# ScalarE schedule of the feed-forward squaring: the last hidden piece of each row tile carried into the following slot

A Trainium2 kernel in raw Bass, reviewed for correctness before it was run.

## The reference

~~~python
import numpy as np
import jax
import jax.numpy as jnp
def _softmax(x, axis=-1):
    return jax.nn.softmax(x, axis=axis)
def _gelu(x):
    return jax.nn.gelu(x, approximate=True)
def _silu(x):
    return jax.nn.silu(x)
def _sigmoid(x):
    return jax.nn.sigmoid(x)
def _layernorm(x, axis=-1, eps=1e-05):
    m = jnp.mean(x, axis=axis, keepdims=True)
    v = jnp.var(x, axis=axis, keepdims=True)
    return (x - m) / jnp.sqrt(v + eps)
def _scatter_add(tgt, idx, src, axis=0):
    return tgt.at[idx].add(src)
def _segment_sum(src, seg, n):
    return jax.ops.segment_sum(src, seg, n)
kernel_name = 'mk_flamingo_gated_d1_seqx_r4_356c52'
def setup_inputs(seed: int=0):
    np.random.seed(seed)
    _w = jnp.asarray
    def _rec_inputs():
        import jax
        import jax.numpy as jnp
        _rk = jax.random.key(seed)
        x = -0.000125 + 0.9999 * jax.random.normal(jax.random.fold_in(_rk, 1), (32, 128, 512), jnp.float32)
        _lenS = 128 - jax.random.randint(jax.random.fold_in(_rk, 7), (32,), 0, max(1, 128 // 4) + 1, jnp.int32)
        _lenS2 = 128 - jax.random.randint(jax.random.fold_in(_rk, 8), (32,), 0, max(1, 128 // 4) + 1, jnp.int32)
        _ctx_2048P = jax.random.normal(jax.random.fold_in(_rk, 11), (32, 16, 512), jnp.float32)
        _ctx_2048c = jax.random.dirichlet(jax.random.fold_in(_rk, 511), 0.3 * jnp.ones((16,), jnp.float32), (32, 128))
        _ctx_2048t = jnp.einsum('bsk,bkd->bsd', _ctx_2048c, _ctx_2048P)
        _ctx_2048t = _ctx_2048t * jax.lax.rsqrt(jnp.mean(jnp.square(_ctx_2048t)) + 1e-12) * 0.953939
        ctx_2048 = 1.72703e-05 + 1.00003 * (_ctx_2048t + 0.3 * jax.random.normal(jax.random.fold_in(_rk, 611), (32, 128, 512), jnp.float32))
        _g = jax.random.normal(jax.random.fold_in(_rk, 9001), (2, 1), jnp.float32)
        _g = jnp.sign(_g) * jnp.maximum(jnp.abs(_g), 1.0) + (_g == 0) * 1.0
        g_xattn = _g[0]
        g_ffn = _g[1]
        return (x, ctx_2048, g_xattn, g_ffn)
    x, ctx_2048, g_xattn, g_ffn = _rec_inputs()
    def _L0_xattn_setup():
        import jax, jax.numpy as jnp
        import numpy as np
        DIM = 512
        NH = 16
        HD = DIM // NH
        EPS = 1e-06
        IMG_LEN = 257
        def rms_norm(x, w, eps=EPS):
            xf = x.astype(jnp.float32)
            y = xf * jax.lax.rsqrt(jnp.mean(xf * xf, axis=-1, keepdims=True) + eps)
            return y.astype(x.dtype) * w
        def linear(x, w, b):
            return jnp.einsum('blc,oc->blo', x, w) + b
        def attention(q, k, v):
            scale = 1.0 / jnp.sqrt(jnp.asarray(HD, q.dtype))
            scores = jnp.einsum('bqhd,bkhd->bhqk', q, k) * scale
            probs = jax.nn.softmax(scores, axis=-1)
            return jnp.einsum('bhqk,bkhd->bqhd', probs, v)
        key = jax.random.key(seed)
        ks = jax.random.split(key, 12)
        B, L = (2, 2048)
        s = 0.02
        inp = {'x': jax.random.normal(ks[0], (B, L, DIM), jnp.float32), 'context': jax.random.normal(ks[1], (B, 769, DIM), jnp.float32), 'q_w': jax.random.normal(ks[2], (DIM, DIM), jnp.float32) * s, 'q_b': jnp.zeros((DIM,), jnp.float32), 'k_w': jax.random.normal(ks[3], (DIM, DIM), jnp.float32) * s, 'k_b': jnp.zeros((DIM,), jnp.float32), 'v_w': jax.random.normal(ks[4], (DIM, DIM), jnp.float32) * s, 'v_b': jnp.zeros((DIM,), jnp.float32), 'k_img_w': jax.random.normal(ks[5], (DIM, DIM), jnp.float32) * s, 'k_img_b': jnp.zeros((DIM,), jnp.float32), 'v_img_w': jax.random.normal(ks[6], (DIM, DIM), jnp.float32) * s, 'v_img_b': jnp.zeros((DIM,), jnp.float32), 'o_w': jax.random.normal(ks[7], (DIM, DIM), jnp.float32) * s, 'o_b': jnp.zeros((DIM,), jnp.float32), 'norm_q_w': jnp.ones((DIM,), jnp.float32), 'norm_k_w': jnp.ones((DIM,), jnp.float32), 'norm_k_img_w': jnp.ones((DIM,), jnp.float32)}
        return inp
    _L0_xattn_all = _L0_xattn_setup()
    _L0_xattn_in = {k: v for k, v in _L0_xattn_all.items() if k in ('q_w', 'q_b', 'k_w', 'k_b', 'v_w', 'v_b', 'k_img_w', 'k_img_b', 'v_img_w', 'v_img_b', 'o_w', 'o_b', 'norm_q_w', 'norm_k_w', 'norm_k_img_w')}
    del _L0_xattn_all
    def _L0_ffn_setup():
        import jax, jax.numpy as jnp
        import numpy as np
        DIM = 512
        HIDDEN = 2048
        GROUP = 64
        def _ternary_weight(w, group_size):
            wb = w.astype(jnp.bfloat16)
            wg = wb.reshape(-1, group_size)
            scale = jnp.clip(jnp.mean(jnp.abs(wg), axis=-1, keepdims=True), 1e-08, None)
            q = jnp.clip(jnp.round(wg / scale), -1.0, 1.0)
            qs = (q * scale).reshape(w.shape).astype(w.dtype)
            return w + jax.lax.stop_gradient(qs - w)
        def _rms_norm(x):
            eps = jnp.asarray(jnp.finfo(x.dtype).eps, x.dtype)
            ms = jnp.mean(jnp.square(x), axis=-1, keepdims=True)
            return x * jax.lax.rsqrt(ms + eps)
        key = jax.random.key(seed)
        k_x, k_fc, k_proj = jax.random.split(key, 3)
        x = jax.random.normal(k_x, (4, 1024, DIM), dtype=jnp.float32)
        W_fc = jax.random.normal(k_fc, (HIDDEN, DIM), dtype=jnp.float32) / np.sqrt(DIM)
        W_proj = jax.random.normal(k_proj, (DIM, HIDDEN), dtype=jnp.float32) / np.sqrt(HIDDEN)
        return {'x': x, 'W_fc': W_fc, 'W_proj': W_proj}
    _L0_ffn_all = _L0_ffn_setup()
    _L0_ffn_in = {k: v for k, v in _L0_ffn_all.items() if k in ('W_fc', 'W_proj')}
    del _L0_ffn_all
    return {'x': x, 'ctx_2048': ctx_2048, 'g_xattn': g_xattn, 'g_ffn': g_ffn, 'L0_xattn_q_w': _L0_xattn_in['q_w'], 'L0_xattn_q_b': _L0_xattn_in['q_b'], 'L0_xattn_k_w': _L0_xattn_in['k_w'], 'L0_xattn_k_b': _L0_xattn_in['k_b'], 'L0_xattn_v_w': _L0_xattn_in['v_w'], 'L0_xattn_v_b': _L0_xattn_in['v_b'], 'L0_xattn_k_img_w': _L0_xattn_in['k_img_w'], 'L0_xattn_k_img_b': _L0_xattn_in['k_img_b'], 'L0_xattn_v_img_w': _L0_xattn_in['v_img_w'], 'L0_xattn_v_img_b': _L0_xattn_in['v_img_b'], 'L0_xattn_o_w': _L0_xattn_in['o_w'], 'L0_xattn_o_b': _L0_xattn_in['o_b'], 'L0_xattn_norm_q_w': _L0_xattn_in['norm_q_w'], 'L0_xattn_norm_k_w': _L0_xattn_in['norm_k_w'], 'L0_xattn_norm_k_img_w': _L0_xattn_in['norm_k_img_w'], 'L0_ffn_W_fc': _L0_ffn_in['W_fc'], 'L0_ffn_W_proj': _L0_ffn_in['W_proj']}
def reference(x, ctx_2048, g_xattn, g_ffn, L0_xattn_q_w, L0_xattn_q_b, L0_xattn_k_w, L0_xattn_k_b, L0_xattn_v_w, L0_xattn_v_b, L0_xattn_k_img_w, L0_xattn_k_img_b, L0_xattn_v_img_w, L0_xattn_v_img_b, L0_xattn_o_w, L0_xattn_o_b, L0_xattn_norm_q_w, L0_xattn_norm_k_w, L0_xattn_norm_k_img_w, L0_ffn_W_fc, L0_ffn_W_proj):
    import jax
    import jax.numpy as jnp
    def _L0_xattn_ref(x, context, q_w, q_b, k_w, k_b, v_w, v_b, k_img_w, k_img_b, v_img_w, v_img_b, o_w, o_b, norm_q_w, norm_k_w, norm_k_img_w):
        import jax, jax.numpy as jnp
        import numpy as np
        DIM = 512
        NH = 16
        HD = DIM // NH
        EPS = 1e-06
        IMG_LEN = 257
        def rms_norm(x, w, eps=EPS):
            xf = x.astype(jnp.float32)
            y = xf * jax.lax.rsqrt(jnp.mean(xf * xf, axis=-1, keepdims=True) + eps)
            return y.astype(x.dtype) * w
        def linear(x, w, b):
            return jnp.einsum('blc,oc->blo', x, w) + b
        def attention(q, k, v):
            scale = 1.0 / jnp.sqrt(jnp.asarray(HD, q.dtype))
            scores = jnp.einsum('bqhd,bkhd->bhqk', q, k) * scale
            probs = jax.nn.softmax(scores, axis=-1)
            return jnp.einsum('bhqk,bkhd->bqhd', probs, v)
        B, L, _ = x.shape
        ctx_img = context[:, :IMG_LEN]
        ctx_txt = context[:, IMG_LEN:]
        q = rms_norm(linear(x, q_w, q_b), norm_q_w).reshape(B, L, NH, HD)
        k = rms_norm(linear(ctx_txt, k_w, k_b), norm_k_w).reshape(B, -1, NH, HD)
        v = linear(ctx_txt, v_w, v_b).reshape(B, -1, NH, HD)
        k_img = rms_norm(linear(ctx_img, k_img_w, k_img_b), norm_k_img_w).reshape(B, -1, NH, HD)
        v_img = linear(ctx_img, v_img_w, v_img_b).reshape(B, -1, NH, HD)
        img_x = attention(q, k_img, v_img)
        txt_x = attention(q, k, v)
        out = (txt_x + img_x).reshape(B, L, DIM)
        return linear(out, o_w, o_b)
    def _L0_ffn_ref(x, W_fc, W_proj):
        import jax, jax.numpy as jnp
        import numpy as np
        DIM = 512
        HIDDEN = 2048
        GROUP = 64
        def _ternary_weight(w, group_size):
            wb = w.astype(jnp.bfloat16)
            wg = wb.reshape(-1, group_size)
            scale = jnp.clip(jnp.mean(jnp.abs(wg), axis=-1, keepdims=True), 1e-08, None)
            q = jnp.clip(jnp.round(wg / scale), -1.0, 1.0)
            qs = (q * scale).reshape(w.shape).astype(w.dtype)
            return w + jax.lax.stop_gradient(qs - w)
        def _rms_norm(x):
            eps = jnp.asarray(jnp.finfo(x.dtype).eps, x.dtype)
            ms = jnp.mean(jnp.square(x), axis=-1, keepdims=True)
            return x * jax.lax.rsqrt(ms + eps)
        w1 = _ternary_weight(W_fc, GROUP)
        h = jnp.einsum('bsd,hd->bsh', x, w1)
        h = jnp.square(jax.nn.relu(h))
        hn = _rms_norm(h)
        w2 = _ternary_weight(W_proj, GROUP)
        return jnp.einsum('bsh,dh->bsd', hn, w2)
    x = x + jnp.tanh(g_xattn[0]) * _L0_xattn_ref(_layernorm(x, axis=-1), ctx_2048, L0_xattn_q_w, L0_xattn_q_b, L0_xattn_k_w, L0_xattn_k_b, L0_xattn_v_w, L0_xattn_v_b, L0_xattn_k_img_w, L0_xattn_k_img_b, L0_xattn_v_img_w, L0_xattn_v_img_b, L0_xattn_o_w, L0_xattn_o_b, L0_xattn_norm_q_w, L0_xattn_norm_k_w, L0_xattn_norm_k_img_w)
    x = x + jnp.tanh(g_ffn[0]) * _L0_ffn_ref(_layernorm(x, axis=-1), L0_ffn_W_fc, L0_ffn_W_proj)
    return x
_drawn_inputs = setup_inputs
def setup_inputs(seed=0):
    import zlib
    import numpy as np
    out = dict(_drawn_inputs(seed))
    spreads = {'L0_xattn_q_b': (0.0, 0.1),
     'L0_xattn_k_b': (0.0, 0.1),
     'L0_xattn_v_b': (0.0, 0.1),
     'L0_xattn_k_img_b': (0.0, 0.1),
     'L0_xattn_v_img_b': (0.0, 0.1),
     'L0_xattn_o_b': (0.0, 0.1),
     'L0_xattn_norm_q_w': (1.0, 0.2),
     'L0_xattn_norm_k_w': (1.0, 0.2),
     'L0_xattn_norm_k_img_w': (1.0, 0.2)}
    factors = {}
    for name, (base, spread) in spreads.items():
        noise = np.random.default_rng([zlib.crc32(name.encode()), seed]).standard_normal(out[name].shape)
        drawn = base * np.exp(spread * noise) if base else spread * noise
        out[name] = jnp.asarray(drawn.astype(out[name].dtype))
    for name, factor in factors.items():
        out[name] = (out[name] * factor).astype(out[name].dtype)
    return out
~~~

## The kernel before

This version passed the check below.

Parts that the change does not touch are left out, as marked.

~~~python
from contextlib import ExitStack
import concourse.bass as bass
from concourse import mybir
F32 = mybir.dt.float32
F16 = mybir.dt.float16
BF16 = mybir.dt.bfloat16
ALU = mybir.AluOpType
ACT = mybir.ActivationFunctionType
AX = mybir.AxisListType
P = 128
LN_EPS = 1e-5
QK_EPS = 1e-6
FFN_EPS = 2.0 ** -23
TINY = 1e-30
GROUP = 64
TERNARY_CLIP = 1.001171767711639404296875e-08
X_SCALE = 2.0 ** 10
W_MAX = 2.0 ** 10
W_SUM = 2.0 ** 15
C_MAX = 2.0 ** 14
QK_SCALE = 2.0 ** 10
V_SCALE = 2.0 ** -18
LOG_P_SCALE = 9.70406052783923
R_MAX = 181.0
def gated_cross_attention_kernel(nc, x, ctx_t, gains, wq_t, wk_t, wv_t, wo_t, q_b, k_b, o_b, norm_q, norm_k, v_b,
                                 w_fc_t, w_proj_t, out):
    NT = x.shape[0]
    D = x.shape[2]
    C = D // P
    HID = w_fc_t.shape[2]
    M = HID // P
    HD = 32
    H = D // HD
    J = 4
    NG = NT // J
    R = 2 * P
    UP = 4
    LAG = 4
    NU = HID * D // (P * 512)
    HALVES = 11
    TD = 3
    TABS = 4
    TAHEAD = 3
    PR = 3
    assert C == 4 and M == 4 * UP and H == 16 and NT % J == 0
    stack = ExitStack()
    with stack:
        def sb(name, shape, dt=F32):
            return stack.enter_context(nc.sbuf_tensor(name, shape, dt))
        def sem(name):
            return stack.enter_context(nc.semaphore(name))
        def sems(name, n):
            return [sem(f"{name}{i}") for i in range(n)]
        score_ps = [stack.enter_context(nc.psum_tensor(f"score_ps{i}", [P, 512], F32)) for i in range(4)]
        k_ps, q_ps, v_ps = score_ps[0:3]
        up_pair = stack.enter_context(nc.psum_tensor("up_pair", [P, 1024], F32))
        up_ps, up_b = up_pair[:, 0:512], up_pair[:, 512:1024]
        mix_ps, tr_a = (stack.enter_context(nc.psum_tensor(n, [P, 512], F32)) for n in ("mix_ps", "tr_a"))
# ... lines 59 to 513 left out
                pe.wait_ge(plo_ready, 4 * t + 3)
                project(v_ps, ct_hi, ct_lo, 2, v_done)
            def next_context(t):
                pe.wait_ge(attn_ready, 2 * t + 2)
                pe.wait_ge(ctx_part_ready, t + 3)
                spread(tr_a, ctx_part[:, :], ctx_spread, ident_b)
            def warm(n, t=0):
                pe.wait_ge(w_hi_ready, 1)
                need(pe, attn_ready, 2 * t - 1)
                for _ in range(n):
                    nc.tensor.matmul(mix_ps[:, 0:384], group_mean[:, :], warm_rows, start=True, stop=True)
            def first_slot():
                scores(0)
                ternary_pair(1)
                warm(3)
                warm(4)
                warm(6)
                next_keys(0)
                next_queries(0)
                values(0)
                next_values(0)
                next_context(0)
                ternary_pair(2)
            def early_slot(t):
                p = 4 * t - 1
                scores(t)
                ternary_pair(p)
                if t == 1:
                    warm(5, t)
                    warm(5, t)
                if t == 1:
                    warm(4, t)
                ternary_pair(p + 1)
                project_out(t - 1)
                if t == 2:
                    spread_fc_top()
                next_keys(t)
                next_queries(t)
                values(t)
                next_values(t)
                next_context(t)
                if t == 2:
                    warm(5, 3)
                ternary_pair(p + 2)
                ternary_pair(p + 3)
            def middle_slot(t):
                s = t - 1
                n = 2 * HALVES + 6 * (t - 3)
                scores(t)
                ternary_half(n)
                warm(6, t)
                warm(6, t)
                warm(4, t)
                project_out(s)
                ternary_half(n + 1)
                next_keys(t)
                ffn_up(0, s, 0, up_ps, 1)
                ternary_half(n + 2)
                next_queries(t)
                values(t)
                ffn_up(0, s, 1, up_ps, 1)
                ternary_half(n + 3)
                next_values(t)
                next_context(t)
                ffn_up(0, s, 2, up_ps, 1)
                if s == 2:
                    ternary_half(n + 4)
                else:
                    ffn_down(0, range(0, 4), mix_ps)
                ffn_up(0, s, 3, up_ps, 1)
                if s == 2:
                    ternary_half(n + 5)
            def slot(t):
                s = t - 1
                g, j = s // J, s % J
                more = not last_slot(t)
                scores(t)
                ffn_down(s - LAG, range(4, 12), mix_ps)
                ffn_down(s - LAG, range(12, 15), mix_ps)
                ffn_down(s - LAG, range(15, 16), mix_ps)
                if s % 2 == 0:
                    square_sums(s - LAG)
                project_out(s)
                if more:
                    next_keys(t)
                ffn_up(g, j, 0, up_b)
                if more:
                    next_queries(t)
                else:
                    ffn_up(g, j, 1, up_ps)
                values(t)
                if more:
                    ffn_up(g, j, 1, up_ps)
                    next_values(t)
                if t + 2 < NT:
                    next_context(t)
                ffn_up(g, j, 2, up_b)
                if more:
                    ffn_up(g, j, 3, up_ps)
                ffn_down(s + 1 - LAG, range(0, 4 if more else 16), mix_ps)
                if not more:
                    project_out(t)
                    ffn_up(g, j, 3, up_ps)
            def closing_slot():
                g, j = NG - 1, J - 1
                ffn_up(g, j, 0, up_b)
                ffn_up(g, j, 1, up_ps)
                ffn_down(NT - LAG, range(0, 4), k_ps)
                ffn_up(g, j, 2, up_b)
                ffn_down(NT - LAG, range(4, 8), k_ps)
                ffn_up(g, j, 3, up_ps)
            def last_piece(n):
                ffn_up(NG, n // UP, n % UP, score_ps[1 + n % 3], 3)
            spread_context(0, up_b)
            first_rows()
            spread_weight(0, up_b)
            spread_weight(1, up_b)
            project_first(q_ps, xt_hi, xhi_ready, xt_lo, xlo_ready, 0, q_done)
            spread_weight(2, up_b)
            project_first(k_ps, ct_hi, chi_ready, ct_lo, clo_ready, 1, k_done)
            constant_row()
            project_first(v_ps, ct_hi, chi_ready, ct_lo, clo_ready, 2, v_done)
            spread_weight(3, up_ps)
            spread_context(1, up_ps[:, P:2 * P])
            ternary_pair(0)
            first_slot()
            for t in range(1, 3):
                early_slot(t)
            for t in range(3, J + 1):
                middle_slot(t)
            for t in range(J + 1, NT):
                slot(t)
            closing_slot()
            last_piece(0)
            ffn_down(NT - LAG, range(8, 12), k_ps)
            last_piece(1)
            ffn_down(NT - LAG, range(12, 16), k_ps)
            square_sums(NT - LAG)
            pe.wait_ge(x1_ready, NT)
            for n in range(2, 6):
                last_piece(n)
                ffn_down(NT - 3, range(4 * n - 8, 4 * n - 4), tr_a)
            last_piece(6)
            last_piece(7)
            pe.wait_ge(out_ready, NT - LAG)
            ffn_down(NT - 2, range(0, 16), mix_ps)
            square_sums(NT - 2)
            pe.wait_ge(out_ready, NT - 2)
            ffn_down(NT - 1, range(0, 16), tr_a)
        @block.scalar
        def _(act):
            def copy_hi(dst, src, done, scale=1.0):
                nc.scalar.activation(dst, src, ACT.Copy, scale=scale).then_inc(done, 1)
            def x_hi_first():
                act.wait_ge(xt_done, 1)
                copy_hi(xt_hi, tr_a[:, :], xhi_ready)
            def x_hi(t):
                act.wait_ge(xn_ready, t + 1)
                need(act, xt_in, 16 * (t - 1))
                copy_hi(x_rows[:, 0, :], xn[:, :], xhi_ready)
            def q_hi(t):
                act.wait_ge(qrms_ready, t + 1)
                need(act, qt_in, 16 * t)
                nc.scalar.activation(q_rows[:, 0, :], q_raw[:, :], ACT.Identity, scale=q_rms[:, :]).then_inc(qhi_ready, 1)
            def k_hi(t):
                act.wait_ge(kw_ready, t + 1)
                act.wait_ge(krms_ready, t + 1)
                need(act, kt_in, 16 * t)
                nc.scalar.activation(k_rows[:, 0, :], k_weighted[:, :], ACT.Identity,
                                     scale=k_rms[:, :]).then_inc(khi_ready, 1)
            def context_hi(t, par):
                act.wait_ge(ctx_scale_ready, t + 1)
                need(act, v_done, t)
                nc.scalar.activation(ct_hi[:, :], ctx_sb[par][:, :], ACT.Identity,
                                     scale=ctx_scale[:, :]).then_inc(chi_ready, 1)
            def square_sum(t, raw, raw_ready, total, done, other, others):
                act.wait_ge(raw_ready, t + 1)
                need(act, done, t)
                need(act, other, others)
                nc.scalar.activation(square_out[:, :], raw[:, :], ACT.Square,
                                     accum_out=total[:, :]).then_inc(done, 1)
            def v_hi_of(t):
                act.wait_ge(v_done, t + 1)
                need(act, pv_done, 4 * t)
                copy_hi(v_hi[:, :, 0:HD], v_ps[:, :].rearrange("p (h d) -> p h d", d=HD), vhi_ready, V_SCALE)
            def relu(g, j, f, src):
                k = piece(J * g + j, f)
                if k == 0:
                    act.wait_ge(ffn_consts, 1)
                act.wait_ge(up_done, k + 1)
                need(act, hlo_ready, k - 2)
                need(act, hh_ready, k - 2)
                nc.scalar.activation(h_sb[k % 3][:, :], src[:, :], ACT.Relu, scale=relu_scale[:, :]).then_inc(relu_ready, 1)
            def halves(g, j, f):
                k, n = piece(J * g + j, f), UP * (j % 2) + f
                act.wait_ge(relu_ready, k + 1)
                nc.scalar.activation(ht_hi[(j // 2 + 1) % 2][:, n * 512:(n + 1) * 512], h_sb[k % 3][:, :],
                                     ACT.Square).then_inc(hhi_ready, 1)
                act.wait_ge(hhi_ready, k + 1)
                nc.scalar.activation(h_sb[k % 3][:, :], h_sb[k % 3][:, :], ACT.Square).then_inc(h_ready, 1)
            def squares(g, j, f):
                k, n = piece(J * g + j, f), UP * (j % 2) + f
                act.wait_ge(h_ready, k + 1)
                if n == 0:
                    need(act, hss_done, 2 * pairs_before(g, j))
                    dst = hh_sum
                else:
                    need(act, hsum_ready, 2 * UP * pairs_before(g, j) + max(0, n - 2))
                    dst = hh_sb[f % 2]
                nc.scalar.activation(dst[:, :], h_sb[k % 3][:, :], ACT.Square).then_inc(hh_ready, 1)
            def ternary_source(p):
                return stage[ternary_stage(p // 2)[0]][:, p % 2 * 1024:(p % 2 + 1) * 1024]
            def ternary_abs(p):
                s, loads = ternary_stage(p // 2)
                act.wait_ge(stage_in[s], 16 * loads)
                need(act, tern_ready, p - TABS + 1)
                nc.scalar.activation(abs_w[p % TABS][:, :], ternary_source(p), ACT.Abs, scale=2.0).then_inc(abs_ready, 1)
            def ternary_sign(p):
                s, loads = ternary_stage(p // 2)
                act.wait_ge(stage_in[s], 16 * loads)
                nc.scalar.activation(ternary_place(p), ternary_source(p), ACT.Sign).then_inc(sign_ready, 1)
            def ternary(p):
                if p < NU:
                    ternary_abs(p)
                    ternary_sign(p)
            def raw_scale(p):
                act.wait_ge(gsum_done, 2 * p + 2)
                need(act, tsigned_ready, p - TD + 1)
                need(act, tmask_ready, p - TD + 1)
                copy_hi(t_scale[p % TD][:, :], up_pair[:, :], raw_ready)
            def normed_hi(t):
                act.wait_ge(x1n_ready, t + 1)
                need(act, ft_in, 16 * t)
                copy_hi(x1_rows[:, 0, :], x1n[:, :], fhi_ready)
            def exps(t, b):
                if t == 0:
                    act.wait_ge(exp_scale_ready, 1)
                act.wait_ge(bias_ready, 4 * t + b + 1)
                for u in range(4):
                    rows = score_ps[b][:, u * P:(u + 1) * P]
                    last = nc.scalar.activation(rows, rows, ACT.Exp, scale=exp_scale[:, :],
                                                bias=exp_bias[:, 4 * b + u:4 * b + u + 1])
                last.then_inc(exp_ready, 1)
            def probs_hi(t, b):
                act.wait_ge(exp_ready, 4 * t + b + 1)
                n = 4 * t + b
                if n >= PR:
                    act.wait_ge(pt_in[(n - PR) % 2], 16 * ((n - PR) // 2 + 1))
                copy_hi(p_rows[n % PR][:, 0, :], score_ps[b][:, :], phi_ready)
            def gains_of():
                act.wait_ge(gain_in_ready, 16)
                nc.scalar.activation(gain[:, :], gain_in[:, :], ACT.Tanh).then_inc(gain_ready, 1)
            def weight_sum(s):
                act.wait_ge(stage_in[s], 16)
                nc.scalar.activation(w_lo[s][:, :, :].rearrange("p c n -> p (c n)"), stage[s], ACT.Abs,
                                     accum_out=w_top[:, s:s + 1]).then_inc(w_top_part[s], 1)
            def weight_hi(s):
                act.wait_ge(w_scale_ready, s + 1)
                nc.scalar.activation(w_hi[s][:, :, :].rearrange("p c n -> p (c n)"), stage[s], ACT.Identity,
                                     scale=w_scale[:, s:s + 1]).then_inc(w_hi_ready, 1)
            def softmax(t):
                for b in range(4):
                    exps(t, b)
                    probs_hi(t, b)
            def attention_hi(t):
                act.wait_ge(attn_ready, 2 * t + 2)
                need(act, at_in, 16 * t)
                copy_hi(at_rows[:, 0, :], attn[:, :], ahi_ready)
            def key_squares(t):
                square_sum(t, k_raw, kraw_ready, k_ss, kss_ready, qss_ready, t)
            def query_squares(t):
                square_sum(t, q_raw, qraw_ready, q_ss, qss_ready, kss_ready, t + 1)
            def first_slot():
                context_hi(1, 1)
                ternary(2)
                softmax(0)
                raw_scale(1)
                key_squares(1)
                ternary_abs(3)
                query_squares(1)
                k_hi(1)
                q_hi(1)
                attention_hi(0)
                ternary_sign(3)
                raw_scale(2)
                v_hi_of(1)
                ternary(4)
                x_hi(2)
            def early_slot(t):
                p = 4 * t - 1
                context_hi(t + 1, (t + 1) % 2)
                raw_scale(p)
                if t == 2:
                    ternary_abs(8)
                if t == 2:
                    ternary_sign(8)
                softmax(t)
                ternary_abs(p + 2)
                raw_scale(p + 1)
                key_squares(t + 1)
                ternary_sign(p + 2)
                query_squares(t + 1)
                k_hi(t + 1)
                q_hi(t + 1)
                ternary_abs(p + 3)
                normed_hi(t - 1)
                attention_hi(t)
                v_hi_of(t + 1)
                raw_scale(p + 2)
                ternary_sign(p + 3)
                x_hi(t + 2)
                ternary(p + 4)
                raw_scale(p + 3)
            def middle_slot(t):
                s = t - 1
                ternary(12 if s == 2 else 15)
                context_hi(t + 1, (t + 1) % 2)
                softmax(t)
                key_squares(t + 1)
                relu(0, s, 0, up_ps)
                k_hi(t + 1)
                halves(0, s, 0)
                query_squares(t + 1)
                normed_hi(s)
                squares(0, s, 0)
                q_hi(t + 1)
                if s == 2:
                    ternary_abs(13)
                relu(0, s, 1, up_ps)
                attention_hi(t)
                halves(0, s, 1)
                v_hi_of(t + 1)
                relu(0, s, 2, up_ps)
                squares(0, s, 1)
                if s == 2:
                    ternary_sign(13)
                halves(0, s, 2)
                x_hi(t + 2)
                relu(0, s, 3, up_ps)
                squares(0, s, 2)
                if s == 2:
                    ternary(14)
                halves(0, s, 3)
                squares(0, s, 3)
            def slot(t):
                s = t - 1
                g, j = s // J, s % J
                more = not last_slot(t)
                if more:
                    context_hi(t + 1, (t + 1) % 2)
                softmax(t)
                if more:
                    key_squares(t + 1)
                relu(g, j, 0, up_b)
                halves(g, j, 0)
                if more:
                    k_hi(t + 1)
                    query_squares(t + 1)
                normed_hi(s)
                squares(g, j, 0)
                if more:
                    q_hi(t + 1)
                relu(g, j, 1, up_ps)
                attention_hi(t)
                halves(g, j, 1)
                if more:
                    v_hi_of(t + 1)
                squares(g, j, 1)
                relu(g, j, 2, up_b)
                halves(g, j, 2)
                if t + 2 < NT:
                    x_hi(t + 2)
                squares(g, j, 2)
                relu(g, j, 3, up_ps)
                halves(g, j, 3)
                squares(g, j, 3)
            def closing_slot():
                g, j = NG - 1, J - 1
                relu(g, j, 0, up_b)
                halves(g, j, 0)
                normed_hi(NT - 1)
                relu(g, j, 1, up_ps)
                squares(g, j, 0)
                halves(g, j, 1)
                relu(g, j, 2, up_b)
                squares(g, j, 1)
                halves(g, j, 2)
                relu(g, j, 3, up_ps)
                squares(g, j, 2)
                halves(g, j, 3)
                squares(g, j, 3)
            weight_sum(0)
            x_hi_first()
            weight_hi(0)
            gains_of()
            weight_sum(2)
            weight_hi(1)
            context_hi(0, 0)
            weight_hi(2)
            square_sum(0, q_raw, qraw_ready, q_ss, qss_ready, kss_ready, 0)
            weight_sum(3)
            q_hi(0)
            square_sum(0, k_raw, kraw_ready, k_ss, kss_ready, qss_ready, 1)
            k_hi(0)
            v_hi_of(0)
            ternary(0)
            x_hi(1)
            weight_hi(3)
            raw_scale(0)
            ternary(1)
            first_slot()
            for t in range(1, 3):
                early_slot(t)
            for t in range(3, J + 1):
                middle_slot(t)
            for t in range(J + 1, NT):
                slot(t)
            closing_slot()
            for j in range(2):
                for f in range(UP):
                    relu(NG, j, f, score_ps[1 + (UP * j + f) % 3])
                    halves(NG, j, f)
                    squares(NG, j, f)
        @block.vector
        def _(dve):
            def sub_lo(dst, src, hi, hi_ready, n, done):
                dve.wait_ge(hi_ready, n)
                nc.vector.tensor_tensor(dst, src, hi, ALU.subtract).then_inc(done, 1)
            def row_stats(src, raw, mv, pair, done, n):
                first = 4 * n + 1
                nc.vector.bn_stats(raw[:, :], src).then_inc(done, 1)
                dve.wait_ge(consts_ready, 5)
                dve.wait_ge(done, first)
                nc.vector.bn_aggr(mv[:, :], raw[:, :]).then_inc(done, 1)
                dve.wait_ge(done, 4 * n + 2)
                nc.vector.tensor_scalar(pair[:, 0:1], mv[:, 0:1], -1.0, None, ALU.mult).then_inc(done, 1)
                nc.vector.tensor_scalar(pair[:, 1:2], mv[:, 1:2], LN_EPS, X_SCALE ** -2, ALU.add,
                                        ALU.mult).then_inc(done, 1)
            def x_stats(t, b, times):
                dve.wait_ge(x_in[b], 16 * times)
                need(dve, xn_ready, t)
                row_stats(x_sb[b][:, :], ln1_raw, ln1_mv, ln1_in, ln1_ready, t)
            def context_max(t, par, times):
                dve.wait_ge(ctx_in[par], 16 * times)
                need(dve, ctx_spread, t)
                nc.vector.tensor_reduce(ctx_part[:, :], ctx_sb[par][:, :], AX.X, ALU.max,
                                        apply_absolute_value=True).then_inc(ctx_part_ready, 1)
            def context_top(t, spread=tr_a):
                dve.wait_ge(ctx_spread, t + 1)
                need(dve, ctx_step_ready, 3 * t)
                nc.vector.tensor_reduce(ctx_top[:, :], spread[:, 0:P], AX.X, ALU.max).then_inc(ctx_top_ready, 1)
            def output_scale(par, top):
                return nc.vector.tensor_scalar(o_unscale[par][:, :], top[:, :], TINY, o_unscale0[:, :], ALU.max, ALU.mult)
            def context_scale(t, par):
                dve.wait_ge(ctx_top_ready, t + 1)
                need(dve, chi_ready, t)
                need(dve, clo_ready, t)
                need(dve, kraw_ready, t)
                need(dve, x1_ready, t - 2)
                nc.vector.tensor_scalar(ctx_step[:, :], ctx_top[:, :], TINY, 1.0 / C_MAX, ALU.max,
                                        ALU.mult).then_inc(ctx_step_ready, 1)
                nc.vector.tensor_scalar(k_unscale[:, :], ctx_top[:, :], TINY, k_unscale0[:, :], ALU.max,
                                        ALU.mult).then_inc(ctx_step_ready, 1)
                if t == 0:
                    nc.vector.tensor_copy(ctx_top0[:, :], ctx_top[:, :]).then_inc(ctx_step_ready, 1)
                else:
                    output_scale(par, ctx_top).then_inc(ctx_step_ready, 1)
                dve.wait_ge(ctx_step_ready, 3 * t + 3)
                nc.vector.reciprocal(ctx_scale[:, :], ctx_step[:, :]).then_inc(ctx_scale_ready, 1)
            def x_lo_first():
                sub_lo(xt_lo, tr_a[:, :], xt_hi, xhi_ready, 1, xlo_ready)
            def x_lo(t):
                need(dve, xt_in, 16 * (t - 1))
                sub_lo(x_rows[:, 1, :], xn[:, :], x_rows[:, 0, :], xhi_ready, t + 1, xlo_ready)
            def q_lo(t):
                dve.wait_ge(qhi_ready, t + 1)
                need(dve, qt_in, 16 * t)
                nc.vector.scalar_tensor_tensor(out=q_rows[:, 1, :], in0=q_raw[:, :], scalar=q_rms[:, :],
                                               in1=q_rows[:, 0, :], op0=ALU.mult, op1=ALU.subtract).then_inc(qlo_ready, 1)
            def k_lo(t):
                dve.wait_ge(khi_ready, t + 1)
                need(dve, kt_in, 16 * t)
                nc.vector.scalar_tensor_tensor(out=k_rows[:, 1, :], in0=k_weighted[:, :], scalar=k_rms[:, :],
                                               in1=k_rows[:, 0, :], op0=ALU.mult, op1=ALU.subtract).then_inc(klo_ready, 1)
            def context_lo(t, par):
                dve.wait_ge(chi_ready, t + 1)
                dve.wait_ge(ctx_scale_ready, t + 1)
                need(dve, v_done, t)
                nc.vector.scalar_tensor_tensor(out=ct_lo[:, :], in0=ctx_sb[par][:, :], scalar=ctx_scale[:, :],
                                               in1=ct_hi[:, :], op0=ALU.mult, op1=ALU.subtract).then_inc(clo_ready, 1)
            def q_out(t):
                dve.wait_ge(q_done, t + 1)
                if t == 0:
                    dve.wait_ge(qb_in_ready, 16)
                need(dve, qlo_ready, t)
                nc.vector.scalar_tensor_tensor(out=q_raw[:, :], in0=q_ps[:, :], scalar=q_unscale[:, :], in1=qb_sb[:, :],
                                               op0=ALU.mult, op1=ALU.add).then_inc(qraw_ready, 1)
            def k_out(t):
                dve.wait_ge(k_done, t + 1)
                if t == 0:
                    dve.wait_ge(kb_in_ready, 16)
                need(dve, klo_ready, t)
                nc.vector.scalar_tensor_tensor(out=k_raw[:, :], in0=k_ps[:, :], scalar=k_unscale[:, :], in1=kb_sb[:, :],
                                               op0=ALU.mult, op1=ALU.add).then_inc(kraw_ready, 1)
            def v_lo_of(t):
                dve.wait_ge(vhi_ready, t + 1)
                need(dve, pv_done, 4 * t)
                nc.vector.scalar_tensor_tensor(out=v_lo[:, :, 0:HD], in0=v_ps[:, :].rearrange("p (h d) -> p h d", d=HD),
                                               scalar=V_SCALE, in1=v_hi[:, :, 0:HD], op0=ALU.mult,
                                               op1=ALU.subtract).then_inc(vlo_ready, 1)
            def ffn_out(g, j, src):
                dve.wait_ge(down_done, J * g + j - LAG + 1)
                dve.wait_ge(hgain_ready, pairs_before(g, j))
                dve.wait_ge(out_free[j % 2], 16 * (2 * g - 1 + j // 2))
                nc.vector.scalar_tensor_tensor(out=out_sb[j % 2][:, :], in0=src[:, :], scalar=h_gain[:, j % 2:j % 2 + 1],
                                               in1=x1[j][:, :], op0=ALU.mult, op1=ALU.add).then_inc(out_ready, 1)
            def hidden_mean_square(g, j):
                n = pairs_before(g, j)
                dve.wait_ge(hss_done, 2 * n)
                nc.vector.tensor_scalar(h_ms[:, :], up_ps[:, 0:2], ms_scale[:, :], FFN_EPS, ALU.mult,
                                        ALU.add).then_inc(hms_ready, 1)
            def ternary_mask(p):
                dve.wait_ge(tscale_ready, 2 * p + 2)
                if p < NU // 2:
                    dve.wait_ge(fc_cols, p + 1)
                nc.vector.tensor_tensor(abs_w[p % TABS][:, :], abs_w[p % TABS][:, :], t_scale[p % TD][:, :],
                                        ALU.is_gt).then_inc(tmask_ready, 1)
            def ternary_clip(p):
                dve.wait_ge(raw_ready, p + 1)
                nc.vector.tensor_scalar(t_scale[p % TD][:, :], t_scale[p % TD][:, :], TERNARY_CLIP, None,
                                        ALU.max).then_inc(tscale_ready, 2)
            def ternary_half(n):
                p = n // 2
                dve.wait_ge(gsum_done, n + 1)
                need(dve, tsigned_ready, p - TD + 1)
                need(dve, tmask_ready, p - TD + 1)
                nc.vector.tensor_scalar(t_scale[p % TD][:, n % 2 * 512:(n % 2 + 1) * 512], up_b, TERNARY_CLIP, None,
                                        ALU.max).then_inc(tscale_ready, 1)
            def ternary_signed(p):
                dve.wait_ge(sign_ready, p + 1)
                dve.wait_ge(tscale_ready, 2 * p + 2)
                nc.vector.tensor_tensor(ternary_place(p), ternary_place(p), t_scale[p % TD][:, :], ALU.mult).then_inc(tsigned_ready, 1)
            def ternary_final(p):
                dve.wait_ge(tsigned_ready, p + 1)
                dve.wait_ge(tmask_ready, p + 1)
                nc.vector.tensor_tensor(ternary_place(p), ternary_place(p), abs_w[p % TABS][:, :], ALU.mult).then_inc(tern_ready, 1)
            def normed_lo(t):
                need(dve, ft_in, 16 * t)
                sub_lo(x1_rows[:, 1, :], x1n[:, :], x1_rows[:, 0, :], fhi_ready, t + 1, flo_ready)
            def score_top(t, b):
                n, heads = 4 * t + b, slice(4 * b, 4 * b + 4)
                dve.wait_ge(s_done, t + 1)
                if n == 0:
                    dve.wait_ge(exp_scale_ready, 1)
                need(dve, bias_ready, n - 3)
                nc.vector.tensor_reduce(m_top[:, heads], score_ps[b][:, :].rearrange("p (u k) -> p u k", k=P), AX.X,
                                        ALU.max).then_inc(top_ready, 1)
                dve.wait_ge(top_ready, n + 1)
                need(dve, exp_ready, n - 3)
                nc.vector.tensor_scalar(exp_bias[:, heads], m_top[:, heads], minus_scale[:, :], LOG_P_SCALE, ALU.mult,
                                        ALU.add).then_inc(bias_ready, 1)
            def probs_lo(t, b):
                n = 4 * t + b
                if n >= PR:
                    dve.wait_ge(pt_in[(n - PR) % 2], 16 * ((n - PR) // 2 + 1))
                rows = p_rows[n % PR]
                sub_lo(rows[:, 1, :], score_ps[b][:, :], rows[:, 0, :], phi_ready, n + 1, plo_ready)
            def x1_out(t, j):
                dve.wait_ge(o_done, t + 1)
                dve.wait_ge(xb_ready, t + 1)
                need(dve, out_ready, t - LAG + 1)
                nc.vector.scalar_tensor_tensor(out=x1[j][:, :], in0=o_ps[:, :], scalar=o_unscale[t % 3][:, :], in1=xb[:, :],
                                               op0=ALU.mult, op1=ALU.add).then_inc(x1_ready, 1)
            def x1_stats(t, j):
                dve.wait_ge(x1_ready, t + 1)
                need(dve, x1n_ready, t)
                row_stats(x1[j][:, :], ln2_raw, ln2_mv, ln2_in, ln2_ready, t)
            def attention(t, i):
                inv = p_inv[:, 8 * i:8 * i + 8].rearrange("p (b u) -> p b u", u=4)
# ... lines 1093 to 1529 left out
def kernel(x, ctx_2048, g_xattn, g_ffn, L0_xattn_q_w, L0_xattn_q_b, L0_xattn_k_w, L0_xattn_k_b, L0_xattn_v_w,
# ... lines 1531 to 1555 left out
    args = {n: nc.dram_tensor(f"in_{n}", a.shape, mybir.dt.from_np(a.dtype), kind="ExternalInput").ap()
            for n, a in ins.items()}
    out = nc.dram_tensor("out", x.shape, F32, kind="ExternalOutput").ap()
# ... lines 1559 to 1562 left out
~~~

## The change

ScalarE ends each slot with the halves and squares of the fourth hidden piece, and the next tile's softmax queues behind them. The change leaves only `relu(..., 3, up_ps)` at the end of the slot, which frees the PSUM bank for TensorE. A new helper, `late_squares`, does the remaining squaring work in the next slot. In the steady slots it runs right after `softmax(t)`, in the last middle slot after `normed_hi(s)`, and in the closing slot it runs first, so the softmax of the next tile starts earlier.

~~~diff
--- before.py
+++ after.py
@@ -710,8 +710,11 @@
                 nc.scalar.activation(ht_hi[(j // 2 + 1) % 2][:, n * 512:(n + 1) * 512], h_sb[k % 3][:, :],
                                      ACT.Square).then_inc(hhi_ready, 1)
                 act.wait_ge(hhi_ready, k + 1)
                 nc.scalar.activation(h_sb[k % 3][:, :], h_sb[k % 3][:, :], ACT.Square).then_inc(h_ready, 1)
+            def late_squares(t):
+                halves(t // J, t % J, 3)
+                squares(t // J, t % J, 3)
             def squares(g, j, f):
                 k, n = piece(J * g + j, f), UP * (j % 2) + f
                 act.wait_ge(h_ready, k + 1)
                 if n == 0:
@@ -834,8 +837,10 @@
                 k_hi(t + 1)
                 halves(0, s, 0)
                 query_squares(t + 1)
                 normed_hi(s)
+                if s > 2:
+                    late_squares(s - 1)
                 squares(0, s, 0)
                 q_hi(t + 1)
                 if s == 2:
                     ternary_abs(13)
@@ -852,17 +857,16 @@
                 relu(0, s, 3, up_ps)
                 squares(0, s, 2)
                 if s == 2:
                     ternary(14)
-                halves(0, s, 3)
-                squares(0, s, 3)
             def slot(t):
                 s = t - 1
                 g, j = s // J, s % J
                 more = not last_slot(t)
                 if more:
                     context_hi(t + 1, (t + 1) % 2)
                 softmax(t)
+                late_squares(s - 1)
                 if more:
                     key_squares(t + 1)
                 relu(g, j, 0, up_b)
                 halves(g, j, 0)
@@ -884,12 +888,11 @@
                 if t + 2 < NT:
                     x_hi(t + 2)
                 squares(g, j, 2)
                 relu(g, j, 3, up_ps)
-                halves(g, j, 3)
-                squares(g, j, 3)
             def closing_slot():
                 g, j = NG - 1, J - 1
+                late_squares(NT - 2)
                 relu(g, j, 0, up_b)
                 halves(g, j, 0)
                 normed_hi(NT - 1)
                 relu(g, j, 1, up_ps)
~~~

## The check

The check is the build for the chip, then a run in the instruction-level simulator with its race detector on. The run must end, and the outputs must be finite and agree with the reference within bounds. The ways it can end:

A. it passes
B. a data race: two accesses to the same memory (SBUF, PSUM or DRAM) that nothing orders, a PSUM bank conflict among them
C. a semaphore race: a wait that different increments can meet, or an increment or clear that is not ordered with a wait and can change what the wait sees
D. deadlock or hang: instructions wait on each other for ever, whether the build finds the cycle, the simulator stops, or the run times out
E. NaN or inf turns up in an output or on the way
F. wrong values: finite, but they differ from the reference by more than the check allows
G. a read of memory that was never written or still holds another tile's data, or an access out of bounds
H. the build refuses the kernel: no space, an operand or instruction that the hardware rules do not allow, or a check of the builder such as low-precision accumulation
I. the chip stops the program with an error

## The review, before the run

The change touches only the ScalarE stream. No activation is added or dropped, so the risk lies in order: semaphores that count pieces, and the three `h_sb` buffers.

**Numbering.** `piece` is not shown, but its use fixes it. The first `relu` is for tile 2 (`middle_slot(3)`, s = 2), and k == 0 is the first piece. `h_sb[k % 3]`, `up_done >= k + 1` and `relu_ready >= k + 1` imply consecutive numbers. Tile 2 then has k = 0..3 and tile 3 has k = 4..7.

**Coverage.**
- `middle_slot(3)` leaves k = 3 open, and `middle_slot(4)` picks it up through `if s > 2`.
- `slot(5)` picks up tile 3, and each later slot picks up tile s - 1.
- `closing_slot` picks up NT - 2 and keeps its own fourth piece.
- Each deferred piece is therefore visited exactly once.

**h_sb reuse.** `relu` for k overwrites `h_sb[k % 3]` after `need(act, hh_ready, k - 2)`, which means piece k - 3 is finished. In `middle_slot(4)`, `relu(0, 3, 0)` has k = 4 and writes `h_sb[1]`. It needs hh_ready >= 2 and hlo_ready >= 2. Pieces 0 to 2 have been through halves and squares, so this is safe. Piece 3 still sits untouched in `h_sb[0]`.

**PSUM.** `relu` still reads `up_ps` and `up_b` in the old order and still increments `relu_ready`. The freeing of the banks is unchanged.

**hhi_ready, the least trusted place.** `halves` increments this semaphore and then waits on it within the same engine:

`ACT.Square).then_inc(hhi_ready, 1)` followed by `act.wait_ge(hhi_ready, k + 1)`.

That works only if halves run in piece order. The order in `middle_slot(4)` is: `relu(0, s, 0, up_ps)`, `k_hi(t + 1)`, `halves(0, s, 0)`, `query_squares(t + 1)`, `normed_hi(s)`, `late_squares(s - 1)`, `squares(0, s, 0)`.

- After `middle_slot(3)`, the halves of k = 0, 1, 2 have run, so hhi_ready = 3. The relus of k = 0..3 have run, so relu_ready = 4.
- `relu(0, 3, 0)` takes relu_ready to 5.
- `halves(0, 3, 0)` has k = 4. Its wait for relu_ready >= 5 passes, and its first Square takes hhi_ready from 3 to 4.
- It then waits for hhi_ready >= 5.
- The missing increment belongs to `halves(0, 2, 3)`, inside `late_squares(2)`, which stands three calls later in the same ScalarE stream.

The shown code increments hhi_ready only in `halves`. The Trainium skill's page "PSUM — Partial Sum Buffer" says ScalarE's queue is strict FIFO, so the later instruction cannot overtake the wait. ScalarE stops there, and the other engines drain until they wait on it. `for t in range(3, J + 1)` with J = 4 does run t = 4, so the path is taken.

**Could something else fail first?** Piece 4's increment brings hhi_ready to the value that stands for piece 3. A consumer relying on that alone could read unwritten `ht_hi` columns. The low half, however, needs the squared value in `h_sb`, so it should wait on `h_ready`, which stays at 3. That consumer is among the omitted lines, so a small chance remains. All hhi_ready increments shown come from one in-order engine, so no semaphore race appears.

**Steady slots.** `late_squares(s - 1)` precedes `relu(g, j, 0, up_b)` and its halves, so counts run in order. TensorE's `square_sums(s - LAG)` comes after `scores(t)`, so softmax can complete before the late piece is needed there. One doubt is whether omitted VectorE work for that piece sits ahead of `score_top(t, b)`; that would be another cycle, with the same outcome.

**Closing slot.** `late_squares(NT - 2)` stands first, which is in order.

**Numerics, shapes, dtypes.** Unchanged. The sum order per pair would be the same if the stream ran.

Chances: A 4%, B 2%, C 2%, D 89%, E 0.5%, F 1%, G 1%, H 0.3%, I 0.2%.

Forecast: D

## The result

The version deadlocked.

~~~text
DeadlockException: Deadlock detected!
simulate(): machine quiescent with 31 timeline(s) still parked — deadlock:
  core 0 I-10636: parked on SemWait { wait: SyncWait { sync_type: semaphore, id: 180, ant_name: Some("kw_ready"), wait_mode: sem_ge_imm, wait_value: Some(6), wait_reg: None }, receive_overhead_ns: 4 }
  core 0 I-14484: parked on SemWait { wait: SyncWait { sync_type: semaphore, id: 184, ant_name: Some("khi_ready"), wait_mode: sem_ge_imm, wait_value: Some(6), wait_reg: None }, receive_overhead_ns: 11 }
  core 0 I-17859: parked on SemWait { wait: SyncWait { sync_type: semaphore, id: 216, ant_name: Some("hhi_ready"), wait_mode: sem_ge_imm, wait_value: Some(4), wait_reg: None }, receive_overhead_ns: 8 }
  core 0 I-229: parked on SemWait { wait: SyncWait { sync_type: semaphore, id: 185, ant_name: Some("klo_ready"), wait_mode: sem_ge_imm, wait_value: Some(6), wait_reg: None }, receive_overhead_ns: 0 }
  core 0 I-2331: parked on DeviceAcquire { device: Engine { engine: PE, component: WAIT_STAGE }, role: OTHER, parts: DeviceParts { mask: 65535, mode: 0 } }
  core 0 I-2331: parked on SemWait { wait: SyncWait { sync_type: semaphore, id: 137, ant_name: Some("tscale_ready"), wait_mode: sem_ge_imm, wait_value: Some(31), wait_reg: None }, receive_overhead_ns: 29 }
  core 0 I-2333: parked on DeviceAcquire { device: Engine { engine: PE, component: WAIT_STAGE }, role: OTHER, parts: DeviceParts { mask: 65535, mode: 0 } }
  core 0 I-2334: parked on DeviceAcquire { device: Engine { engine: PE, component: WAIT_STAGE }, role: OTHER, parts: DeviceParts { mask: 65535, mode: 0 } }
  core 0 I-2335: parked on DeviceAcquire { device: Engine { engine: PE, component: WAIT_STAGE }, role: OTHER, parts: DeviceParts { mask: 65535, mode: 0 } }
  core 0 I-2336: parked on DeviceAcquire { device: Engine { engine: PE, component: WAIT_STAGE }, role: OTHER, parts: DeviceParts { mask: 65535, mode: 0 } }
  core 0 I-2337: parked on DeviceAcquire { device: Engine { engine: PE, component: WAIT_STAGE }, role: OTHER, parts: DeviceParts { mask: 65535, mode: 0 } }
  core 0 I-2338: parked on DeviceAcquire { device: Engine { engine: PE, component: WAIT_STAGE }, role: OTHER, parts: DeviceParts { mask: 65535, mode: 0 } }
  core 0 I-2339: parked on DeviceAcquire { device: Engine { engine: PE, component: WAIT_STAGE }, role: OTHER, parts: DeviceParts { mask: 65535, mode: 0 } }
  c
~~~

## The repair

A later version passed the same check. Against the failing version:

~~~diff
--- before.py
+++ after.py
@@ -826,26 +826,26 @@
                 ternary_sign(p + 3)
                 x_hi(t + 2)
                 ternary(p + 4)
                 raw_scale(p + 3)
             def middle_slot(t):
                 s = t - 1
                 ternary(12 if s == 2 else 15)
                 context_hi(t + 1, (t + 1) % 2)
                 softmax(t)
+                if s > 2:
+                    late_squares(s - 1)
                 key_squares(t + 1)
                 relu(0, s, 0, up_ps)
                 k_hi(t + 1)
                 halves(0, s, 0)
                 query_squares(t + 1)
                 normed_hi(s)
-                if s > 2:
-                    late_squares(s - 1)
                 squares(0, s, 0)
                 q_hi(t + 1)
                 if s == 2:
                     ternary_abs(13)
                 relu(0, s, 1, up_ps)
                 attention_hi(t)
                 halves(0, s, 1)
                 v_hi_of(t + 1)
                 relu(0, s, 2, up_ps)
~~~

## Which parts matter

Each of these was run through the same check:

- only the part of the repair at lines 835 to 835 (from `key_squares(t + 1)`) of the failing version: failed with a data race ("RaceCondition: Single-core race (core 0) / READ(h_sb0) without proper synchronization with prior op WRITE(h_sb0) which is Activation instruction #220, but this READ is only synchronized with Activation instructions through #215. / Prior Instruction I-10659 : ACT Activation wait:S[hhi_ready]>=4 out=[dt.float32@h_sb0_set:[[512, 128], [1, 512]]] in=[dt.float32@h_sb0_set:[[512, 128], [1, 512]], 0, 1, 0] func=ActivationFunctionType.Square  update:S[h_ready]++1")
- only the part of the repair at lines 841 to 842 (from `if s > 2:`) of the failing version: deadlocked, as before

## Why

**The fault.** The change takes `halves(0, s, 3)` and `squares(0, s, 3)` off the end of `middle_slot`. It puts them back in the next slot behind `k_hi(t + 1)`, `halves(0, s, 0)` and `normed_hi(s)`:

`if s > 2:`
`late_squares(s - 1)`

**The counts.** Pieces are numbered from tile 2, so tile 2 holds k = 0 to 3. `middle_slot(3)` now runs halves for k = 0, 1 and 2, which leaves `hhi_ready` at 3. The fourth increment should come from `halves(0, 2, 3)`, inside `late_squares(2)` in `middle_slot(4)`.

**Where ScalarE stops.** In `middle_slot(4)` its order after `ternary(15)` is `context_hi(5)`, `softmax(4)`, `key_squares(5)`, `relu(0, 3, 0)`, `k_hi(5)`, `halves(0, 3, 0)`, `query_squares(5)`, `normed_hi(3)`, `late_squares(2)`. The only visible wait on `kw_ready` is `act.wait_ge(kw_ready, t + 1)` in `k_hi`. With t = 5 it asks for 6, as I-10636 does.

I-17859 is parked on `hhi_ready` at 4. Had `halves(0, 3, 0)` issued its first Square, the semaphore would have gone from 3 to 4 and released that waiter. So ScalarE had not got past `k_hi(5)`.

**The cycle.** ScalarE waits in `k_hi(5)` for `kw_ready`. Some other engine waits for piece 3's half, which stands after `k_hi(5)` in ScalarE's in-order stream. The cycle closes if the sixth `kw_ready` increment comes after the `hhi_ready` wait on that other engine. The code that sets `kw_ready` and the code of I-17859 are in the omitted lines, so this link is inferred.

The other semaphore waits in the printed part of the list fit this. `khi_ready` at 6 matches `k_lo(5)` on VectorE, and `klo_ready` at 6 comes behind that. The `tscale_ready` wait at 31 on PE fits the ternary halves of `middle_slot(4)`, n = 28 to 31, of which VectorE no longer serves the last two.

**A second stop, not reached.** Even with `kw_ready` at 6, `halves(0, 3, 0)` would raise `hhi_ready` to 4 and then wait for 5. The missing increment stands three calls later in the same stream. This follows from the code and was not run.

**The repair.** It moves the call to just after `softmax(t)`, ahead of `key_squares(t + 1)`, `relu(0, s, 0, up_ps)`, `k_hi(t + 1)` and `halves(0, s, 0)`. Piece 3 then precedes both stopping places and the halves run in piece order. This cures the order and does not silence a check.

**The parts.** The two parts are one move, and each was run alone.
- Deleting the old call alone leaves piece 3 with no halves at all, and the run deadlocked as before.
- Adding the new call alone runs `late_squares(2)` twice. That version got past the deadlock and met a data race instead.

The race fits the repeated call. The second pass squares `h_sb0` in place again, and its `squares` waits for `h_ready` at 4, which the first pass had already met. `halves(0, 3, 0)` waits for its own first Square. Counting one activation per call from that Square, the second in-place Square comes five later, which matches #215 and #220. The tool does not name the reader.

**Not concerned.** The calls to `late_squares` in `slot` and `closing_slot`, and the removals at the slot ends, stand unchanged in the version that passed.

**Not settled.** The list of parked timelines is cut off. No run tested a place between `k_hi(t + 1)` and `halves(0, s, 0)`.

## On a chip

The chip would hang too, because the wait in `k_hi` can be met only after work that stands behind it in ScalarE's own stream. This rests on the code, with the inferred link to the setter of `kw_ready`, and on the Trainium skill's "Debugging Trainium Hangs", which lists an unsatisfiable set of semaphore waits as a cause of kernel hangs.

## The review in hindsight

The letter, the slot and the misplaced call were right. The step that decided it was the count "After `middle_slot(3)`, the halves of k = 0, 1, 2 have run, so hhi_ready = 3", together with the finding that the next increment due stands later in the same in-order stream.

The stopping point was wrong. The review has ScalarE pass `halves(0, 3, 0)`'s first Square and wait for `hhi_ready >= 5`, and says "ScalarE stops there, and the other engines drain until they wait on it." The report shows an unmet wait at 4, so that Square never issued. ScalarE was held earlier, in `k_hi(t + 1)`.

The review listed `k_hi(t + 1)` in its order but did not examine its visible wait, `act.wait_ge(kw_ready, t + 1)`, as a dependence on another engine's progress. It raised that kind of cycle only under "Steady slots". The setter of `kw_ready` is in the omitted lines, so the exact cycle could not be proved by reading. Because ScalarE stopped before piece 4's increment, the early release of a consumer that the review suspected did not happen.

## What to carry to other kernels

When work is deferred on an in-order engine, list every call it now stands behind and every semaphore those calls wait on. If another engine needs the deferred result before it can meet one of those waits, the two stop each other. Where a semaphore counts pieces, check that the pieces still issue in number order at every place the deferred call was put, since one slot variant can be wrong while the others are right. When moving a call, remove the old one in the same step: here a second pass over the same piece met a wait already satisfied, and the run failed with a data race.
